# A change to a kernel

A Trainium2 kernel in raw Bass. Each change is traced through the code before it is run; then its result is given, and at the end why.

## The inputs

From the reference program:

~~~python
kernel_name = 'mk_perceiver_d1_seqx_r4_3c84a5'
~~~

The reference program's inputs, by name, type and shape:

~~~text
x: float32 [1, 128, 256]
ctx_1024: float32 [1, 12544, 256]
L0_xattn_Wq: float32 [256, 256]
L0_xattn_bq: float32 [256]
L0_xattn_Wk: float32 [256, 256]
L0_xattn_bk: float32 [256]
L0_xattn_Wv: float32 [256, 256]
L0_xattn_bv: float32 [256]
L0_xattn_Wo: float32 [256, 256]
L0_xattn_bo: float32 [256]
L0_attn_wg_w: float32 [256, 256]
L0_attn_wg_b: float32 [256]
L0_attn_wq_w: float32 [256, 256]
L0_attn_wq_b: float32 [256]
L0_attn_wk_w: float32 [256, 256]
L0_attn_wk_b: float32 [256]
L0_attn_wv_w: float32 [256, 256]
L0_attn_wv_b: float32 [256]
L0_attn_out_w: float32 [256, 256]
L0_attn_out_b: float32 [256]
L0_ffn_attn_norm_w: float32 [256]
L0_ffn_ffn_norm_w: float32 [256]
L0_ffn_wq: float32 [256, 256]
L0_ffn_wk: float32 [256, 256]
L0_ffn_wv: float32 [256, 256]
L0_ffn_wo: float32 [256, 256]
L0_ffn_router_w: float32 [256, 8]
L0_ffn_w1: float32 [8, 256, 512]
L0_ffn_w3: float32 [8, 256, 512]
L0_ffn_w2: float32 [8, 512, 256]
L0_ffn_freqs_cis: float32 [512, 16]
~~~

## The kernel

This version passes the check below. Parts that the changes do not touch are left out, as marked.

~~~python
from contextlib import ExitStack
import concourse.bass as bass
from concourse import mybir
F32 = mybir.dt.float32
F32R = mybir.dt.float32r
I32 = mybir.dt.int32
ALU = mybir.AluOpType
ACT = mybir.ActivationFunctionType
AX_X = mybir.AxisListType.X
P = 128
D = 256
DC = D // P
H = 16
HD = D // H
VW = HD + 1
PAIRS = H // 2
KEYS = 12544
SK = 256
NS = KEYS // SK
BS = 4
NB = (NS + BS - 1) // BS
LAG = BS + 1
LAST = NS - 1 + LAG
RING = 7
VRING = 8
CRING = 4
GROUPS = 4
GH = H // GROUPS
PROBS = 12
EXPERTS = 8
INNER = 512
IC = INNER // P
SCALE = 0.25
MASKED = -4.0e9
EPS_LN, EPS_RMS, EPS_Z = 1e-5, 1e-6, 1e-6
WEIGHTS = ["xq", "xk", "xv", "xo", "aq", "ak", "av", "ag", "ao", "fq", "fk", "fv", "fo"]
BIASES = ["bxq", "bxv", "bxo", "baq", "bak", "bav", "bag", "bao", "anw", "fnw"]
C_ID, C_BM, C_CA, C_HM, C_LT = 0, 128, 256, 384, 392
C_SEL = C_LT + EXPERTS * EXPERTS
C_N = C_SEL + GH * VW
def block_of(n):
    return n // BS
def first_step(b):
    return b * BS
def last_step(b):
    return min(b * BS + BS, NS) - 1
COUNTING = [
    "ch_ready",
    "cl_ready",
    "k_done",
    "kh_ready",
    "kl_ready",
    "kt_load0",
    "kt_load1",
    "v_done",
    "val_ready",
    "mx_done",
    "mx_read",
    "curmax_ready",
    "mparts_ready",
    "bmax_ready",
    "mt_done",
    "mt_read",
    "max_rows",
    "sc_done",
    "exp_ready",
    "pv_done",
    "part_ready",
    "pool_kt",
    "pool_qmat",
]
ONCE = [
    "pool_setup", "dve_ident", "dve_pvzero", "act_wkvh", "dve_wkvl", "dve_vbias",
    "dve_xn", "pe_xnT", "dve_xnT", "pe_q", "dve_qparts", "pe_qT", "dve_q0", "act_q0",
    "dve_dmax", "act_bw", "pe_partT", "dve_partT_read",
    "dve_att", "pe_attT", "dve_attT", "pe_xo",
    "dve_a_xn", "pe_a_xnT", "dve_a_xnT", "pe_a_proj", "dve_a_neg", "dve_a_vg", "act_a_exp", "dve_a_qkv",
    "pe_a_qT", "pe_a_kv", "dve_a_kvr", "pe_a_num", "dve_a_out", "pe_a_outT", "dve_a_outT", "pe_a_o",
    "dve_c_xn", "pe_c_xnT", "dve_c_xnT", "pe_c_proj", "dve_c_qk", "pe_c_qkT", "dve_c_kbd",
    "pe_c_scores", "dve_c_masked", "dve_c_max", "dve_c_sub", "act_c_qT", "act_c_exp", "pe_c_pT", "dve_c_pT", "act_c_pT", "pe_c_pv",
    "dve_c_oT", "pe_c_o", "dve_c_att", "pe_c_attT", "dve_c_attT", "pe_c_proj_o",
    "dve_m_t", "dve_m_root", "pe_m_tT", "dve_m_tT", "dve_m_tparts", "act_m_high", "pool_m_low", "dve_m_low", "pe_m_logits", "dve_m_sub", "act_m_exp", "dve_m_w",
    "pe_m_h1", "pe_m_h3", "act_m_sig", "dve_m_g", "pe_m_gT", "act_m_gT", "pe_m_down", "pe_m_all",
    "dve_fin",
]
LOADS = ["ld_x", "ld_const", "ld_q", "ld_k", "ld_v", "ld_ctx0", "ld_ctx1", "ld_ctx2", "ld_ctx3", "ld_small", "ld_tail",
         "ld_experts0", "ld_experts1", "ld_experts2", "ld_experts3", "experts_loaded", "stored"]
def perceiver_layer(nc, dr, out):
    ctx = ExitStack()
    with ctx:
        def sb(name, shape, dt=F32):
            return ctx.enter_context(nc.sbuf_tensor(name, shape, dt))
        S = {n: ctx.enter_context(nc.semaphore(n)) for n in COUNTING + ONCE + LOADS + ["dve_chain"]}
        x = sb("x_in", [P, D])
        router = sb("router", [P, DC, EXPERTS])
        bias = sb("bias", [P, len(BIASES), D])
        kbias = sb("kbias", [P, 2])
        const = sb("const", [P, C_N])
        freqs = sb("freqs", [P, HD])
        ident_r = sb("ident_r", [P, P], F32R)
        ones = sb("ones", [P, 1])
        bmax = sb("bmax", [P, NB, H])
        small = sb("small", [P, 512])
        merged_t = sb("merged", [P, H * VW])
        m_scale = sb("m_scale", [P, 1])
        xn = sb("xn", [P, D])
        xnT = sb("xnT", [P, DC, P])
        stepmax = sb("stepmax", [P, BS, H])
        curmax = sb("curmax", [P, H])
        maxparts = sb("maxparts", [P, 8, 2, PAIRS], F32R)
        maxT = sb("maxT", [32, P], F32R)
        ARENA = 187 * 1024 - 128
        arena_start = (nc.sbuf_base + 31) // 32 * 32
        arena_end = arena_start + ARENA
        sb("arena", [P, ARENA // 4])
        at = [arena_start]
        def place(name, shape, dt=F32):
            size = 4
            for n in shape[1:]:
                size *= n
            h = nc.alloc_sbuf_tensor_at(name, shape, dt, offset=at[0])
            at[0] += (size + 31) // 32 * 32
            assert at[0] <= arena_end, (name, at[0] - arena_end)
            return h
        kT = place("kT", [P, RING, PAIRS, SK], F32R)
        val = place("val", [P, VRING, 2, H, VW])
        qmat = [place(f"qmat{i}", [P, PAIRS, 2, P], F32R) for i in range(2)]
        qM = place("qM", [P, PAIRS, 2, P], F32R)
        probs_start = at[0]
        probs = [place(f"probs{i}", [P, GH, P]) for i in range(PROBS)]
        tail_start = at[0]
        ctxT = [place(f"ctxT{i}", [P, DC, SK]) for i in range(CRING)]
        cparts = [place(f"cparts{i}", [P, 2, DC, SK], F32R) for i in range(2)]
        wk = place("wk", [P, 2, DC, D], F32R)
        wv = place("wv", [P, 2, DC, D], F32R)
        temps_start = at[0]
        vbias = place("vbias", [P, 2, D])
        kst = [place(f"kst{i}", [P, 2, 2 * SK], F32R) for i in range(2)]
        parts = place("parts", [P, NB, GROUPS * P])
        parts_start = temps_start + 8 * D + 2 * 4096
        at[0] = parts_start
        w = {n: place("w_" + n, [P, DC, D]) for n in ("xk", "xv", "xq")}
        qparts = place("qparts", [P, PAIRS, 2, 4, HD], F32R)
        qnat = place("qnat", [P, D])
        at[0] = tail_start
        for n in WEIGHTS[3:]:
            w[n] = place("w_" + n, [P, DC, D])
        assert at[0] <= temps_start
        at[0] = arena_start
        weights_start = at[0]
        w13 = [place(n, [P, EXPERTS, DC, INNER]) for n in ("w1", "w3")]
# ... lines 152 to 164 left out
        kbd = place("kbd", [P, DC, H // DC, P])
        oT = place("oT", [P, GROUPS, P])
        vaug = place("vaug", [P, H, VW])
        kvr = place("kvr", [P, DC, P + H // DC])
        x1, x2, xl, hres = (place(n, [P, D]) for n in ("x1", "x2", "xl", "hres"))
# ... lines 170 to 172 left out
        B = [ctx.enter_context(nc.psum_tensor(f"bank{i}", [P, 512], F32)) for i in range(8)]
        k_bank, v_bank, mx_bank, sc_bank, pv_bank = B[0], B[1], B[2:4], B[4:7], B[7]
        ident = const[:, C_ID:C_ID + P]
        def bv(first, n=1):
            i = BIASES.index(first)
            return bias[:, i:i + n, :]
        def per_head(v, n):
            return v.unsqueeze(2).broadcast_to([v.shape[0], v.shape[1], n])
        def over_heads(v, n):
            return v.unsqueeze(1).broadcast_to([v.shape[0], n, v.shape[1]])
        block = ctx.enter_context(nc.Block())
        @block.sync
        def _(sp):
            def weight(name):
                return w[name][:, :, :], dr["w_" + name].rearrange("(c p) n -> p c n", p=P)
            def ctx_load(n):
                if n >= CRING:
                    sp.wait_ge(S["cl_ready"], n - CRING + 1)
                sp.dma_start(ctxT[n % CRING][:, :, :], dr["ctxT"][n]).then_inc(S[f"ld_ctx{n % CRING}"], 16)
            def keys_place(n):
                sp.wait_ge(S["kl_ready"], n + 1)
                sp.wait_ge(S["pool_kt"], min(n + 1, RING))
                if n >= RING:
                    sp.wait_ge(S["sc_done"], 8 * (n - RING) + 8)
                for a in range(2):
                    for seg, part in enumerate((0, 1, 0)):
                        row = 64 * a + HD * seg
                        sp.dma_start(kT[row:row + HD, n % RING, :, :].bitcast(F32).rearrange("d (i t) k -> d i (t k)", t=2),
                                     kst[n % 2][64 * a:64 * a + 64, part, :].bitcast(F32)
                                     ).then_inc(S[f"kt_load{n % 2}"], 16)
            def max_rows(b):
                sp.wait_ge(S["mt_read"], b + 1)
                sp.wait_ge(S["pool_qmat"], min(b, 1) + 1)
                if b >= 2:
                    sp.wait_ge(S["sc_done"], 8 * last_step(b - 2) + 8)
                for a in range(2):
                    row = 64 * a + 3 * HD
                    sp.dma_start(qmat[b % 2][row:row + 2, :, a, :].bitcast(F32),
                                 maxT[2 * PAIRS * a:2 * PAIRS * (a + 1), :].bitcast(F32)
                                 ).then_inc(S["max_rows"], 16)
# ... lines 213 to 224 left out
            for t in range(-2, NS + 1):
# ... lines 226 to 236 left out
                if t == NS - 2:
                    sp.wait_ge(S["v_done"], 2 * NS)
                    for name in WEIGHTS[3:]:
                        sp.dma_start(*weight(name)).then_inc(S["ld_tail"], 16)
            sp.wait_ge(S["pv_done"], 2 * NS)
            for e in range(0, EXPERTS, 2):
                for big, name in zip(w13, ("w1", "w3")):
# ... lines 244 to 257 left out
        def _(pool):
            def context_low(n):
                pool.wait_ge(S["ch_ready"], n + 1)
                pool.tensor_tensor(cparts[n % 2][:, 1, :, :], ctxT[n % CRING][:, :, :],
                                   cparts[n % 2][:, 0, :, :].bitcast(F32), ALU.subtract
                                   ).then_inc(S["cl_ready"], 1)
            def key_ones(r):
                pool.memset(kT[:, r, :, :].bitcast(F32), 1.0).then_inc(S["pool_kt"], 1)
            def queries(b):
                if b == 0:
                    pool.wait_ge(S["dve_q0"], 1)
                    pool.wait_ge(S["act_q0"], 1)
                pool.tensor_copy(qmat[b][:, :, :, :], qM[:, :, :, :]).then_inc(S["pool_qmat"], 1)
# ... lines 271 to 273 left out
            pool.memset(qM[:, :, :, :].bitcast(F32), 0.0)
            pool.memset(val[:, :, :, :, HD:VW], 1.0).then_inc(S["pool_setup"], 1)
            key_ones(0)
            context_low(0)
            key_ones(1)
            for t in range(-2, NS):
                if t + 3 < NS:
                    context_low(t + 3)
                if 2 <= t + 4 < RING:
# ... lines 283 to 285 left out
            for e in range(2):
                for which in range(2):
                    pool.wait_ge(S["act_m_high"], 2 * e + which + 1)
                    for c in range(DC):
                        last = pool.tensor_tensor(low13[which][:, e, c, :], w13[which][:, e, c, :],
                                                  high13[:, e, which, c, :].bitcast(F32), ALU.subtract)
                    last.then_inc(S["pool_m_low"], 1)
        @block.scalar
        def _(act):
            def context_high(n):
                act.wait_ge(S[f"ld_ctx{n % CRING}"], 16 * (n // CRING) + 16)
                if n >= 2:
                    act.wait_ge(S["v_done"], 2 * (n - 2) + 2)
                act.activation(cparts[n % 2][:, 0, :, :], ctxT[n % CRING][:, :, :], ACT.Copy
                               ).then_inc(S["ch_ready"], 1)
            def keys_high(n):
                act.wait_ge(S["k_done"], n + 1)
                if n >= 2:
                    act.wait_ge(S[f"kt_load{n % 2}"], 96 * (n // 2))
                for t in range(2):
                    last = act.activation(kst[n % 2][:, 0, t * SK:(t + 1) * SK], k_bank[:, t * SK:(t + 1) * SK],
                                          ACT.Identity, bias=kbias[:, t:t + 1])
                last.then_inc(S["kh_ready"], 1)
            def exponential(n, q):
                k = 8 * n + q
                act.wait_ge(S["sc_done"], k + 1)
                if k >= PROBS:
                    act.wait_ge(S["pv_done"], (k - PROBS) // GROUPS + 1)
                act.activation(probs[k % PROBS][:, :, :], sc_bank[k % 3][:, :].rearrange("p (h q) -> p h q", q=P),
                               ACT.Exp).then_inc(S["exp_ready"], 1)
            def part_out(b):
                act.wait_ge(S["pv_done"], 2 * last_step(b) + 2)
                act.activation(parts[:, b, :], pv_bank[:, :], ACT.Copy).then_inc(S["part_ready"], 1)
            act.wait_ge(S["ld_k"], 32)
            act.activation(wk[:, 0, :, :], w["xk"][:, :, :], ACT.Copy).then_inc(S["act_wkvh"], 1)
            context_high(0)
            act.wait_ge(S["ld_v"], 16)
            act.activation(wv[:, 0, :, :], w["xv"][:, :, :], ACT.Copy).then_inc(S["act_wkvh"], 1)
            for t in range(-2, LAST + 2):
                for q in range(8):
                    n = t - LAG
                    if 0 <= n < NS:
                        exponential(n, q)
                    if q == 1 and t + 3 < NS:
                        context_high(t + 3)
                    if q == 2:
                        for b in range(NB):
                            if n - 1 == last_step(b):
                                part_out(b)
                    if q == 4 and t + 2 < NS:
                        keys_high(t + 2)
                    if t == -2 and q == 5:
                        act.wait_ge(S["pool_setup"], 1)
                        act.wait_ge(S["pe_qT"], 2)
                        for a in range(2):
                            rows = slice(64 * a, 64 * a + 64)
                            last = act.activation(qM[rows, PAIRS // 2:PAIRS, a, :],
                                                  mx_bank[1][rows, :].rearrange("p (h q) -> p h q", q=P), ACT.Copy)
                        last.then_inc(S["act_q0"], 1)
                    if t == NS + 1 and q == 2:
                        act.wait_ge(S["dve_dmax"], 1)
                        act.activation(bmax[:, :, :], bmax[:, :, :], ACT.Exp).then_inc(S["act_bw"], 1)
            act.wait_ge(S["dve_a_neg"], 1)
            act.activation(tc[:, :], tc[:, :], ACT.Exp).then_inc(S["act_a_exp"], 1)
            act.wait_ge(S["dve_a_vg"], 1)
            act.activation(tb[:, D:2 * D], tb[:, D:2 * D], ACT.Exp, scale=-1.0).then_inc(S["act_a_exp"], 1)
            act.wait_ge(S["pe_c_qkT"], 2)
            act.activation(xnT[:, :, :], B[5][:, 0:D].rearrange("p (c n) -> p c n", n=P), ACT.Copy
                           ).then_inc(S["act_c_qT"], 1)
            for g in range(GROUPS):
                act.wait_ge(S["dve_c_sub"], g + 1)
                for h in range(GH * g, GH * (g + 1)):
                    last = act.activation(sm[:, h, :], sm[:, h, :], ACT.Exp, scale=SCALE,
                                          bias=small[:, 48 + h:49 + h])
                last.then_inc(S["act_c_exp"], 1)
            for g in (1, 3):
                act.wait_ge(S["pe_c_pT"], g + 1)
                act.activation(pT[:, GH * g:GH * (g + 1), :],
                               B[g][:, :].rearrange("p (h q) -> p h q", q=P), ACT.Copy).then_inc(S["act_c_pT"], 1)
            def highs(e, i):
                for which in range(2):
                    for c in range(DC):
                        last = act.activation(high13[:, i, which, c, :], w13[which][:, e, c, :], ACT.Copy)
                    last.then_inc(S["act_m_high"], 1)
            act.wait_ge(S["experts_loaded"], 1)
            highs(0, 0)
            highs(1, 1)
            act.wait_ge(S["dve_m_sub"], 1)
            act.activation(small[:, 8:16], small[:, 8:16], ACT.Exp).then_inc(S["act_m_exp"], 1)
            act.wait_ge(S["dve_m_root"], 1)
            def sigmoid(e, i):
                act.wait_ge(S["pe_m_h1"], e + 1)
                if not isinstance(e, int) or e >= 2:
                    act.wait_ge(S["dve_m_g"], e - 1)
                act.activation(sig[i], B[i][:, :], ACT.Sigmoid, scale=m_scale[:, :]).then_inc(S["act_m_sig"], 1)
            def gated_out(e, i, loaded=None):
                if loaded is not None:
                    act.wait_ge(S["experts_loaded"], loaded)
                act.wait_ge(S["pe_m_gT"], e + 1)
                if not isinstance(e, int) or e >= 2:
                    act.wait_ge(S["pe_m_down"], e - 1)
                act.activation(gT[i], B[4 + i][:, :], ACT.Copy).then_inc(S["act_m_gT"], 1)
            sig = [sm[:, 4 * i:4 * i + 4, :].rearrange("p a b -> p (a b)") for i in range(2)]
            gT = [pT[:, 4 * i:4 * i + 4, :].rearrange("p a b -> p (a b)") for i in range(2)]
# ... lines 390 to 405 left out
        def _(pe):
            def transpose_d(src, bank, done):
                for c in range(DC):
                    last = pe.transpose(bank[:, c * P:(c + 1) * P], src[:, c * P:(c + 1) * P], ident)
                last.then_inc(S[done], 1)
            def project(srcT, names, bank):
                for i, name in enumerate(names):
                    for c in range(DC):
                        last = pe.matmul(bank[:, i * D:(i + 1) * D], srcT[:, c, :], w[name][:, c, :],
                                         start=(c == 0), stop=(c == DC - 1))
                return last
            products = [(pw, pc, c) for pw, pc in ((0, 0), (1, 0), (0, 1)) for c in range(DC)]
            def keys(n, t, half):
                if (t, half) == (0, 0):
                    pe.wait_ge(S["cl_ready"], n + 1)
                    if n == 1:
                        pe.wait_ge(S["kl_ready"], 1)
                for i in range(3 * half, 3 * half + 3):
                    pw, pc, c = products[i]
                    last = pe.matmul(k_bank[:, t * SK:(t + 1) * SK], wk[:, pw, c, t * P:(t + 1) * P], cparts[n % 2][:, pc, c, :],
                                     start=(i == 0), stop=(i == 5))
                if (t, half) == (1, 1):
                    last.then_inc(S["k_done"], 1)
            def values(n, j, half):
                if (j, half) == (0, 0) and n >= 1:
                    turned = [b for b in range(NB) if last_step(b) == n - 3]
                    if turned:
                        pe.wait_ge(S["mt_read"], turned[0] + 1)
                    else:
                        pe.wait_ge(S["val_ready"], n)
# ... lines 436 to 441 left out
            def keys_placed(n):
                pe.wait_ge(S[f"kt_load{n % 2}"], 96 * (n // 2) + 96)
            def max_scores(n, p):
                m = 8 * n + p
                if m >= 2:
                    pe.wait_ge(S["mx_read"], m - 1)
                for a in range(2):
                    if p == 0 and a == 1 and 0 < n + 2 < NS:
                        pe.wait_ge(S["kl_ready"], n + 2)
                    last = pe.matmul(mx_bank[p % 2][:, a * SK:(a + 1) * SK], qM[:, p, a, :], kT[:, n % RING, p, :],
                                     start=True, stop=True)
                last.then_inc(S["mx_done"], 1)
            def turn_max(b):
                pe.wait_ge(S["mparts_ready"], 2 * b + 2)
                pe.wait_ge(S["val_ready"], min(last_step(b) + 3, NS))
                pe.transpose(v_bank[:, 0:P].bitcast(F32R), maxparts[:, :, :, :].rearrange("q a s p -> q (a s p)"),
                             ident_r[:, :]).then_inc(S["mt_done"], 1)
            def scores(n, q):
                k, b, j, g = 8 * n + q, block_of(n), q // GROUPS, q % GROUPS
                if n == first_step(b) and q == 0:
                    pe.wait_ge(S["max_rows"], 32 * (b + 1))
                if k >= 3:
                    pe.wait_ge(S["exp_ready"], k - 2)
                for i in range(2):
                    p = 2 * g + i
                    if q == 0 and i == 1 and n + LAG < NS:
                        keys_placed(n + LAG)
                    last = pe.matmul(sc_bank[k % 3][:, i * 2 * P:(i + 1) * 2 * P], kT[:, n % RING, p, j * P:(j + 1) * P],
                                     qmat[b % 2][:, p, :, :], start=True, stop=True)
                last.then_inc(S["sc_done"], 1)
            def weighted_values(n, j):
                b, ch = block_of(n), 2 * n + j
                first, last_chunk = ch == 2 * first_step(b), ch == 2 * last_step(b) + 1
                if first and b > 0:
                    pe.wait_ge(S["part_ready"], b)
                if ch == 0:
                    pe.wait_ge(S["dve_pvzero"], 1)
                for g in range(GROUPS):
                    pe.wait_ge(S["exp_ready"], GROUPS * ch + g + 1)
                    for r in range(GH):
                        last = pe.matmul(pv_bank[32 * r:32 * r + VW, g * P:(g + 1) * P], val[:, n % VRING, j, GH * g + r, :],
                                         probs[(GROUPS * ch + g) % PROBS][:, r, :], start=(first and g == 0), stop=last_chunk,
                                         skip_group_check=True)
                last.then_inc(S["pv_done"], 1)
            def keep_busy(n):
                for _ in range(n):
                    pe.matmul(B[6][:, 0:P], ident, ident, start=True, stop=True)
            def turn_part(b):
                pe.wait_ge(S["part_ready"], b + 1)
                if b == 0:
                    pe.wait_ge(S["kl_ready"], NS)
                if b == 1:
                    pe.wait_ge(S["mt_read"], NB)
                if b >= 2:
                    pe.wait_ge(S["dve_partT_read"], b - 1)
                for g in range(GROUPS):
                    last = pe.matmul(B[b % 2][:, g * GH * VW:(g + 1) * GH * VW], parts[:, b, g * P:(g + 1) * P],
                                     const[:, C_SEL:C_SEL + GH * VW], start=True, stop=True)
                last.then_inc(S["pe_partT"], 1)
            pe.wait_ge(S["ld_const"], 16)
            pe.wait_ge(S["dve_xn"], 1)
            transpose_d(xn, B[4], "pe_xnT")
            pe.wait_ge(S["dve_wkvl"], 1)
            for t in range(2):
                for half in range(2):
                    keys(0, t, half)
            pe.wait_ge(S["dve_xnT"], 1)
            pe.wait_ge(S["ld_q"], 32)
            project(xnT, ["xq"], B[5]).then_inc(S["pe_q"], 1)
# ... lines 511 to 530 left out
            for t in range(LAST + 2):
                n = t - LAG
                for q in range(8):
                    if q == 0 and n < 0:
                        keys_placed(t)
                    if 0 <= n < NS:
                        scores(n, q)
                    if t < NS:
                        max_scores(t, q)
                    if q == 2:
                        for b in range(NB):
                            if t == last_step(b) + 1:
                                turn_max(b)
                    if t + 2 < NS:
                        if q < 4:
                            keys(t + 2, q // 2, q % 2)
                        else:
                            values(t + 2, (q - 4) // 2, q % 2)
                    if q == 1 and 0 <= n - 1:
                        weighted_values(n - 1, 0)
                        weighted_values(n - 1, 1)
                    if t > NS and q % 4 == 3 and 2 * (t - NS - 1) + q // 4 < NB - 3:
                        turn_part(2 * (t - NS - 1) + q // 4)
            for b in range(NB - 3, NB):
                turn_part(b)
            keep_busy(8)
            pe.wait_ge(S["dve_att"], 1)
            transpose_d(xn, B[0], "pe_attT")
            keep_busy(3)
            pe.wait_ge(S["dve_attT"], 1)
            pe.wait_ge(S["ld_tail"], 16 * (len(WEIGHTS) - 3))
            pe.wait_ge(S["ld_small"], 48)
            project(xnT, ["xo"], B[1]).then_inc(S["pe_xo"], 1)
            keep_busy(6)
            pe.wait_ge(S["dve_a_xn"], 1)
            transpose_d(xn, B[0], "pe_a_xnT")
            keep_busy(3)
# ... lines 568 to 661 left out
            def turn(e, i):
                pe.wait_ge(S["dve_m_g"], e + 1)
                if not isinstance(e, int) or e >= 2:
                    pe.wait_ge(S["act_m_gT"], e - 1)
                for k in range(IC):
                    last = pe.transpose(B[4 + i][:, k * P:(k + 1) * P], sm[:, 8 + 4 * i + k, :], ident)
                last.then_inc(S["pe_m_gT"], 1)
            def down(e, i, first, final):
                pe.wait_ge(S["act_m_gT"], e + 1)
                for k in range(IC):
                    last = pe.matmul(B[6][:, 0:D], pT[:, 4 * i + k, :], w2[:, e, k, :],
                                     start=(first and k == 0), stop=(final and k == IC - 1))
                last.then_inc(S["pe_m_down"], 1)
                if final:
                    return last
# ... lines 677 to 693 left out
        def _(dve):
            links = [0]
            def link(ins):
                links[0] += 1
                ins.then_inc(S["dve_chain"], 1)
                dve.wait_ge(S["dve_chain"], links[0])
            def root_guess(v, y):
                link(dve.tensor_scalar(y.bitcast(I32), v.bitcast(I32), -0.5, float(0x5F3759DF), ALU.mult, ALU.add))
            def root_steps(minus_half_v, y, tmp):
                for _ in range(3):
                    link(dve.tensor_scalar(tmp, y, y, minus_half_v, ALU.mult, ALU.mult))
                    link(dve.tensor_scalar(y, tmp, 1.5, y, ALU.add, ALU.mult))
            def moments(src):
                link(dve.bn_stats(small[:, 0:6], src))
                link(dve.bn_aggr(small[:, 6:8], small[:, 0:6]))
# ... lines 709 to 712 left out
            def variance():
                dve.tensor_scalar(ln_half, var, EPS_LN, -0.5, ALU.add, ALU.mult)
                link(dve.tensor_scalar(ln_var, var, EPS_LN, None, ALU.add))
            def layernorm(dst, src):
                moments(src)
                variance()
                root_guess(ln_var, ln_root)
                root_steps(ln_half, ln_root, ln_tmp)
                return dve.tensor_scalar(dst, src, mean, ln_root, ALU.subtract, ALU.mult)
            def turned(dst, bank, pe_signal, signal):
                dve.wait_ge(S[pe_signal], 1)
                dve.tensor_copy(dst[:, :, :], bank[:, 0:D].rearrange("p (c n) -> p c n", n=P)).then_inc(S[signal], 1)
            def keys_low(n):
                dve.wait_ge(S["kh_ready"], n + 1)
                for t in range(2):
                    cols = slice(t * SK, (t + 1) * SK)
                    last = dve.scalar_tensor_tensor(kst[n % 2][:, 1, cols], k_bank[:, cols], kbias[:, t:t + 1],
                                                    kst[n % 2][:, 0, cols].bitcast(F32), ALU.add, ALU.subtract)
                last.then_inc(S["kl_ready"], 1)
            def values_out(n):
                dve.wait_ge(S["v_done"], 2 * n + 2)
                if n >= VRING:
                    dve.wait_ge(S["pv_done"], 2 * (n - VRING) + 2)
                dve.tensor_tensor(val[:, n % VRING, :, :, 0:HD].rearrange("p j h d -> p (j h) d"),
                                  v_bank[:, :].rearrange("p (g d) -> p g d", d=HD),
                                  vbias[:, :, :].rearrange("p j (h d) -> p (j h) d", d=HD), ALU.add
                                  ).then_inc(S["val_ready"], 1)
            def step_max(n, p):
                dve.wait_ge(S["mx_done"], 8 * n + p + 1)
                dve.tensor_reduce(stepmax[:, n % BS, 2 * p:2 * p + 2],
                                  mx_bank[p % 2][:, :].rearrange("p (a k) -> p a k", a=2), AX_X, ALU.max
                                  ).then_inc(S["mx_read"], 1)
            def block_max(b):
                dve.wait_ge(S["mx_read"], 8 * last_step(b) + 8)
                count = last_step(b) + 1 - first_step(b)
                dve.tensor_reduce(curmax[:, :], stepmax[:, 0:count, :].rearrange("p s h -> p h s"), AX_X, ALU.max
                                  ).then_inc(S["curmax_ready"], 1)
                dve.wait_ge(S["curmax_ready"], b + 1)
                if b >= 1:
                    dve.wait_ge(S["mt_done"], b)
                heads = curmax[:, :].rearrange("q (p a) -> q a p", a=2)
                dve.tensor_scalar(maxparts[:, 0:2, 0, :], heads, -1.0, None, ALU.mult).then_inc(S["mparts_ready"], 1)
                dve.wait_ge(S["mparts_ready"], 2 * b + 1)
                dve.scalar_tensor_tensor(maxparts[:, 0:2, 1, :], heads, -1.0, maxparts[:, 0:2, 0, :].bitcast(F32),
                                         ALU.mult, ALU.subtract).then_inc(S["mparts_ready"], 1)
                dve.tensor_scalar(bmax[:, b, :], curmax[:, :], 1.0, None, ALU.mult).then_inc(S["bmax_ready"], 1)
            def max_turned(b):
                dve.wait_ge(S["mt_done"], b + 1)
                if b >= 1:
                    dve.wait_ge(S["max_rows"], 32 * b)
                dve.tensor_copy(maxT[:, :], v_bank[0:32, 0:P]).then_inc(S["mt_read"], 1)
            dve.memset(pv_bank[:, :], 0.0).then_inc(S["dve_pvzero"], 1)
            dve.wait_ge(S["ld_x"], 16)
            layernorm(xn[:, :], x[:, :]).then_inc(S["dve_xn"], 1)
            dve.wait_ge(S["act_wkvh"], 1)
            dve.tensor_tensor(wk[:, 1, :, :], w["xk"][:, :, :], wk[:, 0, :, :].bitcast(F32), ALU.subtract
                              ).then_inc(S["dve_wkvl"], 1)
            turned(xnT, B[4], "pe_xnT", "dve_xnT")
            dve.wait_ge(S["act_wkvh"], 2)
            dve.tensor_tensor(wv[:, 1, :, :], w["xv"][:, :, :], wv[:, 0, :, :].bitcast(F32), ALU.subtract
                              ).then_inc(S["dve_wkvl"], 1)
            dve.wait_ge(S["ld_const"], 16)
            dve.tensor_copy(ident_r[:, :], ident).then_inc(S["dve_ident"], 1)
            keys_low(0)
            dve.wait_ge(S["ld_q"], 32)
            dve.tensor_copy(vbias[:, :, :], over_heads(bv("bxv")[:, 0, :], 2)).then_inc(S["dve_vbias"], 1)
            dve.wait_ge(S["pe_q"], 1)
            link(dve.tensor_tensor(qnat[:, :], B[5][:, 0:D], bv("bxq")[:, 0, :], ALU.add))
            dve.wait_ge(S["pool_setup"], 1)
            q4 = qnat[:, :].rearrange("q (p a d) -> q p a d", a=2, d=HD)
            for seg in (0, 1):
                last = dve.tensor_scalar(qparts[:, :, :, seg, :], q4, SCALE, None, ALU.mult)
            link(last)
            dve.scalar_tensor_tensor(qparts[:, :, :, 2, :], q4, SCALE, qparts[:, :, :, 0, :].bitcast(F32),
                                     ALU.mult, ALU.subtract).then_inc(S["dve_qparts"], 1)
            dve.wait_ge(S["dve_vbias"], 1)
            values_out(0)
# ... lines 790 to 792 left out
                last = dve.tensor_copy(qM[rows, 0:PAIRS // 2, a, :], mx_bank[0][rows, :].rearrange("p (h q) -> p h q", q=P))
            last.then_inc(S["dve_q0"], 1)
            keys_low(1)
            for t in range(LAST + 2):
                for b in range(NB):
                    if t == last_step(b) + 1:
                        block_max(b)
                for q in range(8):
                    if t < NS:
                        step_max(t, q)
                    if q == 1 and t + 1 < NS:
                        values_out(t + 1)
                    if q == 3:
                        for b in range(NB):
                            if t == last_step(b) + 1:
                                max_turned(b)
                    if q == 5 and t + 2 < NS:
                        keys_low(t + 2)
            dve.wait_ge(S["ld_small"], 48)
            dve.wait_ge(S["bmax_ready"], NB)
            link(dve.tensor_reduce(small[:, 16:32], bmax[:, :, :].rearrange("p b h -> p h b"), AX_X, ALU.max))
            dve.tensor_tensor(bmax[:, :, :], bmax[:, :, :], over_heads(small[:, 16:32], NB), ALU.subtract
                              ).then_inc(S["dve_dmax"], 1)
            dve.wait_ge(S["act_bw"], 1)
            merged = merged_t[:, :].rearrange("p (h v) -> p h v", v=VW)
            piece = small[:, 224:224 + H * VW].rearrange("p (h v) -> p h v", v=VW)
            for b in range(NB):
                dve.wait_ge(S["pe_partT"], b + 1)
                bank = B[b % 2][:, 0:H * VW].rearrange("p (h v) -> p h v", v=VW)
                ins = dve.tensor_tensor(merged if b == 0 else piece, bank, per_head(bmax[:, b, :], VW), ALU.mult)
                ins.then_inc(S["dve_partT_read"], 1)
                dve.wait_ge(S["dve_partT_read"], b + 1)
                if b:
                    link(dve.tensor_tensor(merged, merged, piece, ALU.add))
            link(dve.reciprocal(small[:, 32:48], merged[:, :, HD]))
            dve.tensor_tensor(xn[:, :].rearrange("p (h d) -> p h d", d=HD), merged[:, :, 0:HD],
                              per_head(small[:, 32:48], HD), ALU.mult).then_inc(S["dve_att"], 1)
            turned(xnT, B[0], "pe_attT", "dve_attT")
            link(dve.tensor_tensor(x1[:, :], x[:, :], bv("bxo")[:, 0, :], ALU.add))
            dve.wait_ge(S["pe_xo"], 1)
            link(dve.tensor_tensor(x1[:, :], B[1][:, 0:D], x1[:, :], ALU.add))
            moments(x1[:, :])
            dve.tensor_scalar(xn[:, :], x1[:, :], mean, None, ALU.subtract).then_inc(S["dve_a_xn"], 1)
            variance()
            root_guess(ln_var, ln_root)
            turned(xnT, B[0], "pe_a_xnT", "dve_a_xnT")
            root_steps(ln_half, ln_root, ln_tmp)
            dve.wait_ge(S["pe_a_proj"], 1)
            link(dve.scalar_tensor_tensor(ta[:, :], B[1][:, :], ln_root,
                                          bv("baq", 2).rearrange("p s n -> p (s n)"), ALU.mult, ALU.add))
            dve.tensor_scalar(tc[:, :], ta[:, :], 0.0, None, ALU.min).then_inc(S["dve_a_neg"], 1)
            dve.wait_ge(S["act_a_exp"], 1)
            dve.scalar_tensor_tensor(ta[:, :], ta[:, :], 0.0, tc[:, :], ALU.max, ALU.add).then_inc(S["dve_a_qkv"], 1)
            dve.wait_ge(S["pe_a_proj"], 2)
            dve.scalar_tensor_tensor(tb[:, :], B[2][:, :], ln_root,
# ... lines 848 to 851 left out
            dve.wait_ge(S["act_a_exp"], 2)
            link(dve.tensor_scalar(tb[:, D:2 * D], tb[:, D:2 * D], 1.0, None, ALU.add))
            dve.reciprocal(tc[:, 0:P], tb[:, D:D + P])
            dve.wait_ge(S["pe_a_kv"], 1)
            for c in range(DC):
                dve.tensor_tensor(kvr[:, c, 0:P], B[4][:, c * D:c * D + P], const[:, C_BM:C_BM + P], ALU.mult)
                last = dve.tensor_scalar(kvr[:, c, P:P + H // DC], const[:, C_HM:C_HM + H // DC],
                                         B[4][:, c * D + P:c * D + P + 1], None, ALU.mult)
            last.then_inc(S["dve_a_kvr"], 1)
            dve.reciprocal(tc[:, P:D], tb[:, D + P:2 * D])
# ... lines 862 to 912 left out
            def masked(g):
                dve.wait_ge(S["pe_c_scores"], g + 1)
                dve.tensor_tensor(sm[:, GH * g:GH * (g + 1), :], B[4 + g][:, :].rearrange("p (h k) -> p h k", k=P),
                                  over_heads(const[:, C_CA:C_CA + P], GH), ALU.add).then_inc(S["dve_c_masked"], 1)
            def row_max(g):
                dve.wait_ge(S["dve_c_masked"], g + 1)
                dve.tensor_reduce(small[:, 16 + GH * g:16 + GH * (g + 1)], sm[:, GH * g:GH * (g + 1), :], AX_X, ALU.max
                                  ).then_inc(S["dve_c_max"], 1)
            def minus_max(g):
                dve.wait_ge(S["dve_c_max"], g + 1)
                dve.tensor_scalar(small[:, 48 + GH * g:48 + GH * (g + 1)], small[:, 16 + GH * g:16 + GH * (g + 1)],
                                  -SCALE, None, ALU.mult).then_inc(S["dve_c_sub"], 1)
            masked(0)
            for g in range(GROUPS):
# ... lines 927 to 939 left out
            dve.tensor_tensor(xn[:, :].rearrange("p (h d) -> p h d", d=HD), o[:, :, 0:HD],
                              per_head(small[:, 32:48], HD), ALU.mult).then_inc(S["dve_c_att"], 1)
            turned(xnT, B[0], "pe_c_attT", "dve_c_attT")
            dve.wait_ge(S["pe_c_proj_o"], 1)
# ... lines 944 to 948 left out
            dve.tensor_tensor(tparts[:, 1, :, :], B[0][:, 0:D].rearrange("p (c n) -> p c n", n=P),
                              tparts[:, 0, :, :].bitcast(F32), ALU.subtract).then_inc(S["dve_m_tparts"], 1)
            link(dve.bn_aggr(small[:, 6:8], small[:, 0:6]))
            link(dve.tensor_scalar(square, mean, mean, var, ALU.mult, ALU.add))
# ... lines 953 to 960 left out
            E = EXPERTS
# ... lines 962 to 981 left out
            def low(e, i, which):
                dve.wait_ge(S["act_m_high"], 2 * e + (which + 1))
                dve.tensor_tensor(low13[which][:, e, :, :], w13[which][:, e, :, :],
                                  high13[:, i, which, :, :].bitcast(F32), ALU.subtract
                                  ).then_inc(S["dve_m_low"], 1)
# ... lines 987 to 1010 left out
MATRICES = {"w_xq": ("L0_xattn_Wq", True), "w_xk": ("L0_xattn_Wk", True), "w_xv": ("L0_xattn_Wv", True),
# ... lines 1012 to 1016 left out
VECTORS = {"bxq": "L0_xattn_bq", "bxv": "L0_xattn_bv", "bxo": "L0_xattn_bo",
           "baq": "L0_attn_wq_b", "bak": "L0_attn_wk_b", "bav": "L0_attn_wv_b", "bag": "L0_attn_wg_b",
           "bao": "L0_attn_out_b", "anw": "L0_ffn_attn_norm_w", "fnw": "L0_ffn_ffn_norm_w"}
def constants(np):
    c = np.zeros((P, C_N), np.float32)
    i = np.arange(P)
    c[:, C_ID:C_ID + P] = np.eye(P)
    c[:, C_BM:C_BM + P] = i[:, None] // HD == i[None, :] // HD
    c[:, C_CA:C_CA + P] = np.where(i[:, None] >= i[None, :], 0.0, MASKED)
    c[:, C_HM:C_HM + P // HD] = i[:, None] // HD == np.arange(P // HD)[None, :]
    e = np.arange(EXPERTS)
    c[:, C_LT:C_LT + EXPERTS * EXPERTS] = (e[None, :] < e[:, None]).reshape(1, -1)
    v = np.arange(GH * VW)
    c[:, C_SEL:C_SEL + GH * VW] = i[:, None] == (v // VW * 32 + v % VW)[None, :]
    return c
def key_columns(a):
    n = a.ndim - 1
    parted = a.reshape(a.shape[:-1] + (PAIRS // 2, 2, 2, HD))
    return parted.transpose(tuple(range(n)) + (n + 1, n + 2, n + 3, n)).reshape(a.shape)
def kernel(**inputs):
# ... lines 1037 to 1050 left out
    dr = {n: nc.dram_tensor(f"in_{n}", a.shape, mybir.dt.from_np(a.dtype), kind="ExternalInput").ap()
          for n, a in arrays.items()}
    out = nc.dram_tensor("out", (P, D), F32, kind="ExternalOutput").ap()
# ... lines 1054 to 1057 left out
~~~

## The check

Each version is built for the chip and then run in the instruction-level simulator with its race detector on. The run must end, and the outputs must be finite and agree with the reference within bounds. A version can fail by a data race, a semaphore race, a deadlock, NaN or inf, wrong values, a read of memory that it has not written, or a refusal by the build. The simulator fills memory that was never written with NaN and refuses most reads of bytes that still belong to an earlier tile.

## Change 1, to the kernel above

~~~diff
--- before.py
+++ after.py
@@ -58,7 +58,11 @@
     "mx_read",
     "curmax_ready",
     "mparts_ready",
-    "bmax_ready",
+    "fade_diff",
+    "run_kept",
+    "fade_ready",
+    "faded",
+    "joined",
     "mt_done",
     "mt_read",
     "max_rows",
@@ -72,7 +76,7 @@
 ONCE = [
     "pool_setup", "dve_ident", "dve_pvzero", "act_wkvh", "dve_wkvl", "dve_vbias",
     "dve_xn", "pe_xnT", "dve_xnT", "pe_q", "dve_qparts", "pe_qT", "dve_q0", "act_q0",
-    "dve_dmax", "act_bw", "pe_partT", "dve_partT_read",
+    "pe_partT", "dve_partT_read",
     "dve_att", "pe_attT", "dve_attT", "pe_xo",
     "dve_a_xn", "pe_a_xnT", "dve_a_xnT", "pe_a_proj", "dve_a_neg", "dve_a_vg", "act_a_exp", "dve_a_qkv",
     "pe_a_qT", "pe_a_kv", "dve_a_kvr", "pe_a_num", "dve_a_out", "pe_a_outT", "dve_a_outT", "pe_a_o",
@@ -99,13 +103,13 @@
         freqs = sb("freqs", [P, HD])
         ident_r = sb("ident_r", [P, P], F32R)
         ones = sb("ones", [P, 1])
-        bmax = sb("bmax", [P, NB, H])
+        fade = sb("fade", [P, 2, H])
         small = sb("small", [P, 512])
         merged_t = sb("merged", [P, H * VW])
         m_scale = sb("m_scale", [P, 1])
         xn = sb("xn", [P, D])
         xnT = sb("xnT", [P, DC, P])
-        stepmax = sb("stepmax", [P, BS, H])
+        stepmax = sb("stepmax", [P, BS + 1, H])
         curmax = sb("curmax", [P, H])
         maxparts = sb("maxparts", [P, 8, 2, PAIRS], F32R)
         maxT = sb("maxT", [32, P], F32R)
@@ -136,7 +140,7 @@
         temps_start = at[0]
         vbias = place("vbias", [P, 2, D])
         kst = [place(f"kst{i}", [P, 2, 2 * SK], F32R) for i in range(2)]
-        parts = place("parts", [P, NB, GROUPS * P])
+        part = place("part", [P, GROUPS * P])
         parts_start = temps_start + 8 * D + 2 * 4096
         at[0] = parts_start
         w = {n: place("w_" + n, [P, DC, D]) for n in ("xk", "xv", "xq")}
@@ -315,7 +319,14 @@
                                ACT.Exp).then_inc(S["exp_ready"], 1)
             def part_out(b):
                 act.wait_ge(S["pv_done"], 2 * last_step(b) + 2)
-                act.activation(parts[:, b, :], pv_bank[:, :], ACT.Copy).then_inc(S["part_ready"], 1)
+                if b >= 1:
+                    act.wait_ge(S["pe_partT"], b)
+                act.activation(part[:, :], pv_bank[:, :], ACT.Copy).then_inc(S["part_ready"], 1)
+            def fade_out(b):
+                act.wait_ge(S["fade_diff"], b)
+                if b >= 3:
+                    act.wait_ge(S["faded"], b - 2)
+                act.activation(fade[:, b % 2, :], fade[:, b % 2, :], ACT.Exp).then_inc(S["fade_ready"], 1)
             act.wait_ge(S["ld_k"], 32)
             act.activation(wk[:, 0, :, :], w["xk"][:, :, :], ACT.Copy).then_inc(S["act_wkvh"], 1)
             context_high(0)
@@ -342,9 +353,10 @@
                             last = act.activation(qM[rows, PAIRS // 2:PAIRS, a, :],
                                                   mx_bank[1][rows, :].rearrange("p (h q) -> p h q", q=P), ACT.Copy)
                         last.then_inc(S["act_q0"], 1)
-                    if t == NS + 1 and q == 2:
-                        act.wait_ge(S["dve_dmax"], 1)
-                        act.activation(bmax[:, :, :], bmax[:, :, :], ACT.Exp).then_inc(S["act_bw"], 1)
+                    if q == 5:
+                        for b in range(1, NB):
+                            if t == last_step(b) + 1:
+                                fade_out(b)
             act.wait_ge(S["dve_a_neg"], 1)
             act.activation(tc[:, :], tc[:, :], ACT.Exp).then_inc(S["act_a_exp"], 1)
             act.wait_ge(S["dve_a_vg"], 1)
@@ -473,7 +485,7 @@
                 b, ch = block_of(n), 2 * n + j
                 first, last_chunk = ch == 2 * first_step(b), ch == 2 * last_step(b) + 1
                 if first and b > 0:
-                    pe.wait_ge(S["part_ready"], b)
+                    pe.wait_ge(S["joined"], b)
                 if ch == 0:
                     pe.wait_ge(S["dve_pvzero"], 1)
                 for g in range(GROUPS):
@@ -488,14 +500,8 @@
                     pe.matmul(B[6][:, 0:P], ident, ident, start=True, stop=True)
             def turn_part(b):
                 pe.wait_ge(S["part_ready"], b + 1)
-                if b == 0:
-                    pe.wait_ge(S["kl_ready"], NS)
-                if b == 1:
-                    pe.wait_ge(S["mt_read"], NB)
-                if b >= 2:
-                    pe.wait_ge(S["dve_partT_read"], b - 1)
                 for g in range(GROUPS):
-                    last = pe.matmul(B[b % 2][:, g * GH * VW:(g + 1) * GH * VW], parts[:, b, g * P:(g + 1) * P],
+                    last = pe.matmul(pv_bank[:, g * GH * VW:(g + 1) * GH * VW], part[:, g * P:(g + 1) * P],
                                      const[:, C_SEL:C_SEL + GH * VW], start=True, stop=True)
                 last.then_inc(S["pe_partT"], 1)
             pe.wait_ge(S["ld_const"], 16)
@@ -549,10 +555,10 @@
                     if q == 1 and 0 <= n - 1:
                         weighted_values(n - 1, 0)
                         weighted_values(n - 1, 1)
-                    if t > NS and q % 4 == 3 and 2 * (t - NS - 1) + q // 4 < NB - 3:
-                        turn_part(2 * (t - NS - 1) + q // 4)
-            for b in range(NB - 3, NB):
-                turn_part(b)
+                    if q == 3:
+                        for b in range(NB):
+                            if n - 1 == last_step(b):
+                                turn_part(b)
             keep_busy(8)
             pe.wait_ge(S["dve_att"], 1)
             transpose_d(xn, B[0], "pe_attT")
@@ -739,14 +745,16 @@
                                   ).then_inc(S["val_ready"], 1)
             def step_max(n, p):
                 dve.wait_ge(S["mx_done"], 8 * n + p + 1)
-                dve.tensor_reduce(stepmax[:, n % BS, 2 * p:2 * p + 2],
+                dve.tensor_reduce(stepmax[:, 1 + n % BS, 2 * p:2 * p + 2],
                                   mx_bank[p % 2][:, :].rearrange("p (a k) -> p a k", a=2), AX_X, ALU.max
                                   ).then_inc(S["mx_read"], 1)
             def block_max(b):
                 dve.wait_ge(S["mx_read"], 8 * last_step(b) + 8)
                 count = last_step(b) + 1 - first_step(b)
-                dve.tensor_reduce(curmax[:, :], stepmax[:, 0:count, :].rearrange("p s h -> p h s"), AX_X, ALU.max
-                                  ).then_inc(S["curmax_ready"], 1)
+                if b >= 1:
+                    dve.wait_ge(S["run_kept"], b)
+                dve.tensor_reduce(curmax[:, :], stepmax[:, (0 if b else 1):1 + count, :].rearrange("p s h -> p h s"),
+                                  AX_X, ALU.max).then_inc(S["curmax_ready"], 1)
                 dve.wait_ge(S["curmax_ready"], b + 1)
                 if b >= 1:
                     dve.wait_ge(S["mt_done"], b)
@@ -755,12 +763,33 @@
                 dve.wait_ge(S["mparts_ready"], 2 * b + 1)
                 dve.scalar_tensor_tensor(maxparts[:, 0:2, 1, :], heads, -1.0, maxparts[:, 0:2, 0, :].bitcast(F32),
                                          ALU.mult, ALU.subtract).then_inc(S["mparts_ready"], 1)
-                dve.tensor_scalar(bmax[:, b, :], curmax[:, :], 1.0, None, ALU.mult).then_inc(S["bmax_ready"], 1)
+            def fade_diff(b):
+                if b >= 3:
+                    dve.wait_ge(S["faded"], b - 2)
+                dve.tensor_tensor(fade[:, b % 2, :], stepmax[:, 0, :], curmax[:, :], ALU.subtract
+                                  ).then_inc(S["fade_diff"], 1)
+            def keep_running(b):
+                if b >= 1:
+                    dve.wait_ge(S["fade_diff"], b)
+                dve.tensor_scalar(stepmax[:, 0, :], curmax[:, :], 1.0, None, ALU.mult).then_inc(S["run_kept"], 1)
+            def fade_joined(b):
+                dve.wait_ge(S["fade_ready"], b)
+                dve.wait_ge(S["joined"], b)
+                dve.tensor_tensor(merged, merged, per_head(fade[:, b % 2, :], VW), ALU.mult).then_inc(S["faded"], 1)
+            def join(b):
+                dve.wait_ge(S["pe_partT"], b + 1)
+                turned_part = pv_bank[:, 0:H * VW].rearrange("p (h v) -> p h v", v=VW)
+                if b == 0:
+                    dve.tensor_copy(merged, turned_part).then_inc(S["joined"], 1)
+                else:
+                    dve.wait_ge(S["faded"], b)
+                    dve.tensor_tensor(merged, merged, turned_part, ALU.add).then_inc(S["joined"], 1)
             def max_turned(b):
                 dve.wait_ge(S["mt_done"], b + 1)
                 if b >= 1:
                     dve.wait_ge(S["max_rows"], 32 * b)
                 dve.tensor_copy(maxT[:, :], v_bank[0:32, 0:P]).then_inc(S["mt_read"], 1)
+            merged = merged_t[:, :].rearrange("p (h v) -> p h v", v=VW)
             dve.memset(pv_bank[:, :], 0.0).then_inc(S["dve_pvzero"], 1)
             dve.wait_ge(S["ld_x"], 16)
             layernorm(xn[:, :], x[:, :]).then_inc(S["dve_xn"], 1)
@@ -802,28 +831,30 @@
                         step_max(t, q)
                     if q == 1 and t + 1 < NS:
                         values_out(t + 1)
-                    if q == 3:
+                    if q == 2:
                         for b in range(NB):
                             if t == last_step(b) + 1:
                                 max_turned(b)
+                    if q == 3:
+                        for b in range(NB - 1):
+                            if t == last_step(b) + 1:
+                                if b >= 1:
+                                    fade_diff(b)
+                                keep_running(b)
                     if q == 5 and t + 2 < NS:
                         keys_low(t + 2)
+                    if q == 4 and t == NS:
+                        fade_diff(NB - 1)
+                    if q == 6:
+                        for b in range(1, NB):
+                            if t - LAG == last_step(b):
+                                fade_joined(b)
+                    if q == 5:
+                        for b in range(NB):
+                            if t - LAG - 1 == last_step(b):
+                                join(b)
             dve.wait_ge(S["ld_small"], 48)
-            dve.wait_ge(S["bmax_ready"], NB)
-            link(dve.tensor_reduce(small[:, 16:32], bmax[:, :, :].rearrange("p b h -> p h b"), AX_X, ALU.max))
-            dve.tensor_tensor(bmax[:, :, :], bmax[:, :, :], over_heads(small[:, 16:32], NB), ALU.subtract
-                              ).then_inc(S["dve_dmax"], 1)
-            dve.wait_ge(S["act_bw"], 1)
-            merged = merged_t[:, :].rearrange("p (h v) -> p h v", v=VW)
-            piece = small[:, 224:224 + H * VW].rearrange("p (h v) -> p h v", v=VW)
-            for b in range(NB):
-                dve.wait_ge(S["pe_partT"], b + 1)
-                bank = B[b % 2][:, 0:H * VW].rearrange("p (h v) -> p h v", v=VW)
-                ins = dve.tensor_tensor(merged if b == 0 else piece, bank, per_head(bmax[:, b, :], VW), ALU.mult)
-                ins.then_inc(S["dve_partT_read"], 1)
-                dve.wait_ge(S["dve_partT_read"], b + 1)
-                if b:
-                    link(dve.tensor_tensor(merged, merged, piece, ALU.add))
+            dve.wait_ge(S["joined"], NB)
             link(dve.reciprocal(small[:, 32:48], merged[:, :, HD]))
             dve.tensor_tensor(xn[:, :].rearrange("p (h d) -> p h d", d=HD), merged[:, :, 0:HD],
                               per_head(small[:, 32:48], HD), ALU.mult).then_inc(S["dve_att"], 1)
~~~

### Trace

1. Hunks in order.
 - Semaphores: `bmax_ready`, `dve_dmax`, `act_bw` go; `fade_diff`, `run_kept`, `fade_ready`, `faded`, `joined` come.
 - SBUF: `bmax` (832 bytes) becomes `fade` (128 bytes); `stepmax` gains a row (64 bytes); `parts` (13 blocks) becomes one `part` of 2048 bytes.
 - Scalar: `part_out` waits on `pe_partT`; new `fade_out` at q 5; the final exp of `bmax` goes.
 - Tensor: `weighted_values` waits on `joined`; `turn_part` writes `pv_bank` inside the loop at q 3; three waits go.
 - Vector: step maxima move to rows 1..4; new `fade_diff`, `keep_running`, `fade_joined`, `join`; `max_turned` moves to q 2; the final merge goes.

2. Constants: NS = 49, NB = 13, LAG = 5, LAST = 53, and the loops reach t = 54. `last_step` gives 3, 7, ..., 47, 48. `turn_part` and `join` need t = last_step + 6: 9 for b=0, 53 for b=11, 54 for b=12. `fade_joined` needs last_step + 5: 12 for b=1, 52 for b=11, 53 for b=12. `fade_out` runs at 8, ..., 48, 49. Every b is reached.

3. Is the running maximum right? `block_max(0)` reads `stepmax` rows 1:5, so unwritten row 0 is not read. `block_max(1)` waits `run_kept` 1 and reads 0:5. `block_max(12)` has count 1 and reads 0:2, row 0 from `keep_running(11)` at t=48 and row 1 from step 48 (48 % 4 = 0). Since `run_kept` reaches 12, that wait is met. `fade_diff(12)` at t=49, q 4 comes after `block_max(12)`, with row 0 still holding the old maximum because `keep_running` stops at b=11.

4. Hazards on those small tiles. The Trainium skill's VectorE page says back-to-back reads after writes need a semaphore. `fade_diff` follows the `curmax_ready` and `run_kept` waits. `keep_running(b)` overwrites row 0 after waiting `fade_diff >= b`, and increments 1..b give exactly b. `curmax` is rewritten after `run_kept >= b`; its readers in the max parts are behind `mt_done`, awaited in `max_turned`. `step_max` overwrites rows 1.. after the `curmax_ready` wait. No pair is left bare.

5. `fade` slots: b=3 reuses slot 1 after `faded >= 1`, that is `fade_joined(1)`. b=12 at t=49 needs `faded >= 10`; `fade_joined(10)` ran at t=48, q 6. The exp is in place after `fade_diff >= b`, and `fade_joined` waits `fade_ready >= b`. Slots 1 and 0 have no earlier reader at b=1, 2.

6. `merged` order. `join(0)` writes it first, joined=1. `fade_joined(1)` waits joined 1; `join(1)` waits faded 1. At the end: `fade_joined(11)` t=52; `join(11)` t=53, q 5, joined=12; `fade_joined(12)` t=53, q 6 waits joined 12; `join(12)` t=54 waits faded 12; the final wait is joined 13. Each link is carried by a wait.

7. Can `pv_bank` clash? `part_out(b)` reads after `pv_done` 2*last+2; `turn_part` writes after `part_ready` b+1; `join` reads after `pe_partT` b+1; the next block's first matmul waits `joined` b. The bank passes PE, ScalarE, PE, VectorE, PE, always through a semaphore. `part` is rewritten after `pe_partT >= b`.

8. Does the reused bank spoil sums? `turn_part` leaves data on all 128 partitions, columns 0:272, so rows 17..31 of each quadrant are no longer zero. The next block's g=0 matmuls have start for r=0..3, one per quadrant, clearing the bits across the bank (the Trainium skill's PSUM page gives bank times quadrants); g=1..3 then overwrite first and add later. The junk rows are copied to `part`, but `C_SEL` is zero there (only v % 17 < 17 rows are chosen), and they are finite. Columns 272:512 of those rows stay zero from the memset. The four start matmuls in `turn_part` hold nothing to be accumulated later, so clearing bits costs nothing.

9. Deadlock? At t=9 PE issues `weighted_values(3)` at q 1, then at q 3 waits `part_ready` 1. ScalarE reaches `part_out(0)` after exp(4,2), whose scores PE issued at q 2; probs reuse needs pv_done 2n-2=6, met. `join(0)` is at VectorE q 5, after `keys_low(11)`, which needs ScalarE's q 4 `keys_high(11)` and scores q 4; PE issues all these before t=10, q 1, where it waits `joined` 1. The last: `weighted_values(48)` at t=54 waits joined 12, given at t=53; VectorE needs nothing of PE from t=54 for it. `fade_out(b)` at q 5 waits on VectorE q 3 (q 4 at t=49), which waits only on PE up to q 3 of the same t. No cycle appears.

10. `max_turned` at q 2: PE's `turn_max` at q 2 needs `mparts_ready` 2b+2 and `val_ready` t+2; `values_out(t+1)` is at q 1, before it. `max_scores(t,2)` precedes `turn_max` on PE. At b=12 the bound is min(51,49)=49, reached. The earlier position is still late enough.

11. Removed waits. `kl_ready` NS and `mt_read` NB guarded banks 0 and 1; the first later users are the transposes after `dve_att`, and VectorE's last reads there precede it in waited order. ScalarE's bank 0 reads precede `kl_ready`. `keep_busy` writes bank 6; PE has already waited `exp_ready` 392. Tail tiles overlaying the arena are written after joined 13, hence after all PE and ScalarE work.

12. Space and aliases: vbias 2048 plus kst 8192 equals `parts_start`, so `part` covers `w_xk` as before; its readers finish before pv_done 8. The arena and small tiles do not grow. Semaphores total about 125. Each VectorE operation has at most one PSUM input; the turning matmul is fp32 with 68 columns in one bank.

13. Arithmetic: probabilities of block b use the running maximum, fade = exp(old - new) at most 1, and head order 2p+a agrees with 4g+r. Left-out lines might name `bmax`, `piece` or the removed semaphores; the printed ones do not.

14. Weighing: nothing found. The riskiest new access is `turn_part` overwriting `pv_bank` between blocks, closed by `pe.wait_ge(S["joined"], b)` and the start flags at g=0. The forecast is a pass.

Verdict before the run: it passes the check (chance of passing: 90 in 100).

### Result

The version passed the check. It also gave the right result on a Trainium2 chip.

## Why change 1 passed

A near version deadlocked:

~~~text
DeadlockException: Deadlock detected!
simulate(): machine quiescent with 14 timeline(s) still parked — deadlock:
  Core 0: DVE waits for an instruction of its own.
  The program has branches, so an instruction said to be still to come may never run.
  Core 0: DVE is stuck at I-10235 (TensorTensor, kernel.py:778): joined (Sem117) is 11 and must be >= 12. DVE I-10238 (TensorTensor, kernel.py:786) would add 1, but comes 2 instructions after this wait, on the same engine; 1 more instruction would add to it.
  Core 0: ACT is stuck at I-2477 (EventSemaphore, just before kernel.py:32
~~~

From that version to this one:

~~~diff
--- before.py
+++ after.py
@@ -844,10 +844,10 @@
                     if q == 5 and t + 2 < NS:
                         keys_low(t + 2)
-                    if q == 4:
+                    if q == 4 and t == NS:
+                        fade_diff(NB - 1)
+                    if q == 6:
                         for b in range(1, NB):
                             if t - LAG == last_step(b):
                                 fade_joined(b)
-                            if t == NS and b == NB - 1:
-                                fade_diff(b)
                     if q == 5:
                         for b in range(NB):
~~~

The fragile place is the short last block. Full blocks end four steps apart, but block 11 ends at step 47 and block 12 at step 48. So `t - LAG - 1 == last_step(b)` for b=11 and `t - LAG == last_step(b)` for b=12 both hold at t = 53. In that one trip VectorE must issue `join(11)` before `fade_joined(12)`, whose `dve.wait_ge(S["joined"], b)` needs 12. The line `if q == 6:` over `fade_joined(b)` puts it after `if q == 5:` with `join(b)`.

The near version had `fade_joined(b)` under `if q == 4:`. Its message fits exactly: DVE is stuck at I-10235 with `joined` 11 and 12 needed, while I-10238, which would add 1, comes later on the same engine. The one further instruction that adds is `join(12)`. The parked ACT instruction is likely a consequence; its wait is cut off in the message. `fade_diff(NB - 1)` stays at t = 49, q 4 in both, so its move is inert.

The rule comes from the code and the message: a queue cannot pass a wait whose increment stands later on that same queue. For earlier blocks q 4 was harmless, since `join(b - 1)` had run three trips before.

The trace in hindsight. The forecast was right. Step 6 decided it: it has `join(11)` at t=53, q 5 and `fade_joined(12)` at t=53, q 6, the order that the near version broke. Step 14 ranked another access as riskiest.

False steps. Step 9: "which waits only on PE up to q 3 of the same t"; `max_turned` at q 2 also waits `max_rows` 32*b, from the sync queue's DMAs. Step 11: "Tail tiles overlaying the arena are written after joined 13"; the `w13` loads start at `pv_done` 98 and the `WEIGHTS[3:]` loads at `v_done` 98, both before `joined` 13. Step 11 also says of banks 0 and 1 that "the first later users are the transposes after `dve_att`"; that holds for bank 0, while bank 1 is next written by `project(xnT, ["xo"], B[1])`, after the wait on `dve_attT`. None of these changes the outcome.

Step 13 rested partly on left-out lines; the pass settles its doubt about removed names.

To carry over. When a running merge replaces a final one, place by hand each wait and its increment on the same engine for the short last block, where two stages that are normally trips apart can fall in one trip.
